# Re-dividing five PSUM banks between the row-maximum pass and the exponential pass of attention, with the bank-reuse waits of both passes rewritten

A Trainium2 kernel in raw Bass, reviewed for correctness before it was run.

## The reference

~~~python
import numpy as np
import jax
import jax.numpy as jnp
def _softmax(x, axis=-1):
    return jax.nn.softmax(x, axis=axis)
def _gelu(x):
    return jax.nn.gelu(x, approximate=True)
def _silu(x):
    return jax.nn.silu(x)
def _sigmoid(x):
    return jax.nn.sigmoid(x)
def _layernorm(x, axis=-1, eps=1e-05):
    m = jnp.mean(x, axis=axis, keepdims=True)
    v = jnp.var(x, axis=axis, keepdims=True)
    return (x - m) / jnp.sqrt(v + eps)
def _scatter_add(tgt, idx, src, axis=0):
    return tgt.at[idx].add(src)
def _segment_sum(src, seg, n):
    return jax.ops.segment_sum(src, seg, n)
kernel_name = 'mk_adaln_d1_jaxref_r8_812131'
def setup_inputs(seed: int=0):
    np.random.seed(seed)
    _w = jnp.asarray
    def _L0_attn_setup():
        import jax, jax.numpy as jnp
        import numpy as np
        DIM = 128
        HEADS = 16
        HEAD_DIM = DIM // HEADS
        def apply_rope(x):
            B, S, H, D = x.shape
            half = D // 2
            freqs = 1.0 / 10000.0 ** (jnp.arange(half, dtype=jnp.float32) / half)
            pos = jnp.arange(S, dtype=jnp.float32)
            angles = pos[:, None] * freqs[None, :]
            sin = jnp.sin(angles)[None, :, None, :]
            cos = jnp.cos(angles)[None, :, None, :]
            x1, x2 = (x[..., :half], x[..., half:])
            return jnp.concatenate([x1 * cos - x2 * sin, x1 * sin + x2 * cos], axis=-1)
        key = jax.random.key(seed)
        ks = jax.random.split(key, 5)
        x = jax.random.normal(ks[0], (2, 256, DIM), dtype=jnp.float32)
        s = 1.0 / np.sqrt(DIM)
        qkv_w = jax.random.uniform(ks[1], (3 * DIM, DIM), minval=-s, maxval=s, dtype=jnp.float32)
        qkv_b = jax.random.uniform(ks[2], (3 * DIM,), minval=-s, maxval=s, dtype=jnp.float32)
        proj_w = jax.random.uniform(ks[3], (DIM, DIM), minval=-s, maxval=s, dtype=jnp.float32)
        proj_b = jax.random.uniform(ks[4], (DIM,), minval=-s, maxval=s, dtype=jnp.float32)
        return {'x': x, 'qkv_w': qkv_w, 'qkv_b': qkv_b, 'proj_w': proj_w, 'proj_b': proj_b}
    _L0_attn_in = _L0_attn_setup()
    def _L0_ffn_setup():
        import jax, jax.numpy as jnp
        import numpy as np
        NUM_EXPERTS = 160
        TOP_K = 8
        ROUTED_SCALE = 2.5
        HIDDEN = 128
        INTER = 64
        key = jax.random.key(seed)
        ks = jax.random.split(key, 7)
        B, S = (1, 256)
        return {'hidden_states': jax.random.normal(ks[0], (B, S, HIDDEN), dtype=jnp.float32), 'router_w': jax.random.normal(ks[1], (NUM_EXPERTS, HIDDEN), dtype=jnp.float32) * 0.02, 'expert_bias': jnp.zeros((NUM_EXPERTS,), dtype=jnp.float32), 'w_gate': jax.random.normal(ks[2], (NUM_EXPERTS, INTER, HIDDEN), dtype=jnp.float32) * 0.02, 'w_down': jax.random.normal(ks[3], (NUM_EXPERTS, HIDDEN, INTER), dtype=jnp.float32) * 0.02, 'w_gate_shared': jax.random.normal(ks[4], (INTER, HIDDEN), dtype=jnp.float32) * 0.02, 'w_down_shared': jax.random.normal(ks[5], (HIDDEN, INTER), dtype=jnp.float32) * 0.02}
    _L0_ffn_in = _L0_ffn_setup()
    _L0_c = _w((lambda *s: np.random.randn(*s).astype(np.float32) * 0.05)(16, 128))
    _L0_wmod = _w((lambda *s: np.random.randn(*s).astype(np.float32) * 0.05)(128, 6 * 128) * 128 ** (-0.5))
    _d = {'L0_attn_x': _L0_attn_in['x'], 'L0_attn_qkv_w': _L0_attn_in['qkv_w'], 'L0_attn_qkv_b': _L0_attn_in['qkv_b'], 'L0_attn_proj_w': _L0_attn_in['proj_w'], 'L0_attn_proj_b': _L0_attn_in['proj_b'], 'L0_ffn_router_w': _L0_ffn_in['router_w'], 'L0_ffn_expert_bias': _L0_ffn_in['expert_bias'], 'L0_ffn_w_gate': _L0_ffn_in['w_gate'], 'L0_ffn_w_down': _L0_ffn_in['w_down'], 'L0_ffn_w_gate_shared': _L0_ffn_in['w_gate_shared'], 'L0_ffn_w_down_shared': _L0_ffn_in['w_down_shared'], 'L0_c': _L0_c, 'L0_wmod': _L0_wmod}
    _x0 = _d['L0_attn_x']
    _d['L0_attn_x'] = jax.random.normal(jax.random.fold_in(jax.random.key(seed), 1), (16, 512, 128), dtype=_x0.dtype)
    del _x0
    return _d
def reference(L0_attn_x, L0_attn_qkv_w, L0_attn_qkv_b, L0_attn_proj_w, L0_attn_proj_b, L0_ffn_router_w, L0_ffn_expert_bias, L0_ffn_w_gate, L0_ffn_w_down, L0_ffn_w_gate_shared, L0_ffn_w_down_shared, L0_c, L0_wmod):
    def _L0_attn_ref(x, qkv_w, qkv_b, proj_w, proj_b):
        import jax, jax.numpy as jnp
        import numpy as np
        DIM = 128
        HEADS = 16
        HEAD_DIM = DIM // HEADS
        def apply_rope(x):
            B, S, H, D = x.shape
            half = D // 2
            freqs = 1.0 / 10000.0 ** (jnp.arange(half, dtype=jnp.float32) / half)
            pos = jnp.arange(S, dtype=jnp.float32)
            angles = pos[:, None] * freqs[None, :]
            sin = jnp.sin(angles)[None, :, None, :]
            cos = jnp.cos(angles)[None, :, None, :]
            x1, x2 = (x[..., :half], x[..., half:])
            return jnp.concatenate([x1 * cos - x2 * sin, x1 * sin + x2 * cos], axis=-1)
        B, S, D = x.shape
        qkv = x @ qkv_w.T + qkv_b
        q, k, v = jnp.split(qkv, 3, axis=-1)
        q = q.reshape(B, S, HEADS, HEAD_DIM)
        k = k.reshape(B, S, HEADS, HEAD_DIM)
        v = v.reshape(B, S, HEADS, HEAD_DIM)
        q = apply_rope(q)
        k = apply_rope(k)
        scale = 1.0 / np.sqrt(HEAD_DIM)
        attn = jnp.einsum('bqhd,bkhd->bhqk', q, k) * scale
        mask = jnp.triu(jnp.ones((S, S), dtype=bool), k=1)
        attn = jnp.where(mask[None, None], -1000000000.0, attn)
        attn = jax.nn.softmax(attn, axis=-1)
        out = jnp.einsum('bhqk,bkhd->bqhd', attn, v).reshape(B, S, D)
        return out @ proj_w.T + proj_b
    def _L0_ffn_ref(hidden_states, router_w, expert_bias, w_gate, w_down, w_gate_shared, w_down_shared):
        import jax, jax.numpy as jnp
        import numpy as np
        NUM_EXPERTS = 160
        TOP_K = 8
        ROUTED_SCALE = 2.5
        HIDDEN = 128
        INTER = 64
        B, S, H = hidden_states.shape
        x = hidden_states.reshape(-1, H)
        T = x.shape[0]
        logits = x @ router_w.T + expert_bias[None, :]
        probs = jax.nn.sigmoid(logits)
        top_w, top_idx = jax.lax.top_k(probs, TOP_K)
        top_w = top_w / (jnp.sum(top_w, axis=-1, keepdims=True) + 1e-09)
        top_w = top_w * ROUTED_SCALE
        combine = jnp.zeros((T, NUM_EXPERTS), dtype=x.dtype)
        combine = combine.at[jnp.arange(T)[:, None], top_idx].set(top_w)
        h1 = jax.nn.silu(jnp.einsum('th,eih->eti', x, w_gate))
        h1w = h1 * combine.T[:, :, None]
        routed = jnp.einsum('eti,ehi->th', h1w, w_down)
        shared = jax.nn.silu(x @ w_gate_shared.T) @ w_down_shared.T
        return (routed + shared).reshape(B, S, H)
    x = L0_attn_x
    mod = (_silu(L0_c) @ L0_wmod).reshape(L0_c.shape[0], 6, 1, -1)
    sa, ca, ga, sb, cb, gb = (mod[:, 0], mod[:, 1], mod[:, 2], mod[:, 3], mod[:, 4], mod[:, 5])
    ga = (2 * (ga >= 0) - 1) * jnp.maximum(jnp.abs(ga), 0.25)
    gb = (2 * (gb >= 0) - 1) * jnp.maximum(jnp.abs(gb), 0.25)
    h = _layernorm(x, axis=-1) * (1 + ca) + sa
    x = x + ga * _L0_attn_ref(h, L0_attn_qkv_w, L0_attn_qkv_b, L0_attn_proj_w, L0_attn_proj_b)
    h = _layernorm(x, axis=-1) * (1 + cb) + sb
    x = x + gb * _L0_ffn_ref(h, L0_ffn_router_w, L0_ffn_expert_bias, L0_ffn_w_gate, L0_ffn_w_down, L0_ffn_w_gate_shared, L0_ffn_w_down_shared)
    return x
_drawn_inputs = setup_inputs
def setup_inputs(seed=0):
    import zlib
    import numpy as np
    out = dict(_drawn_inputs(seed))
    spreads = {'L0_ffn_expert_bias': (0.0, 0.8)}
    factors = {'L0_attn_qkv_w': 5.559,
     'L0_attn_qkv_b': 6.662,
     'L0_attn_proj_w': 4.401,
     'L0_attn_proj_b': 4.331,
     'L0_ffn_router_w': 8.0,
     'L0_ffn_w_gate': 8.0,
     'L0_ffn_w_down': 8.0,
     'L0_ffn_w_gate_shared': 8.0,
     'L0_ffn_w_down_shared': 8.0,
     'L0_c': 3.022,
     'L0_wmod': 2.897}
    for name, (base, spread) in spreads.items():
        noise = np.random.default_rng([zlib.crc32(name.encode()), seed]).standard_normal(out[name].shape)
        drawn = base * np.exp(spread * noise) if base else spread * noise
        out[name] = jnp.asarray(drawn.astype(out[name].dtype))
    for name, factor in factors.items():
        out[name] = (out[name] * factor).astype(out[name].dtype)
    return out
~~~

## The kernel before

This version passed the check below.

Parts that the change does not touch are left out, as marked.

~~~python
from contextlib import ExitStack
import concourse.bass as bass
import concourse.mybir as mybir
from concourse.alu_op_type import AluOpType as ALU
F32, BF16, I32, U32 = mybir.dt.float32, mybir.dt.bfloat16, mybir.dt.int32, mybir.dt.uint32
ACT = mybir.ActivationFunctionType
AX = mybir.AxisListType
P = 128
NB, S, D = 16, 512, 128
NT = S // P
H, HD = 16, 8
NE, TOPK, INTER = 160, 8, 64
NPAGE = NE + NB * S * TOPK // P
GRP = 4
NGRP = NPAGE // GRP
PCOL = -(-NPAGE // P)
SLOTS = 8
MAXROW = 48
Q_RUNS = ((0, (0, 0, 0)), (3, (1, 1)), (5, (2,)))
K_RUNS = ((0, (0, 1, 2)), (3, (0, 1)), (5, (0,)))
EPS = 1e-5
SCALE = 1.0 / HD ** 0.5
NEG = -3.0e38
WROW = INTER + D
TAKEN = float(2 ** 18)
TILES = 8
DEEP = 8
AHEAD = 4
SWITCH = 56
PUTS = 68
# ... lines 31 to 42 left out
def merge(*streams):
    timed = []
    for order, (steps, start, end, *lag) in enumerate(streams):
        share = (end - start) / len(steps)
        for k, step in enumerate(steps):
            for j, (name, f) in enumerate(step.items()):
                at = start + share * (k + 0.5 + j * (lag[0] if lag else 0.9) / max(len(step) - 1, 1))
                timed.append((at, order, k, j, {name: f}))
    return [t[-1] for t in sorted(timed, key=lambda t: t[:4])]
def run(eng_name, eng, steps):
# ... lines 53 to 55 left out
def build(nc, x, wts, brow, wexp, wds, const, constb, restb, out):
    with ExitStack() as ctx:
        def sb(name, shape, dt=F32):
            return ctx.enter_context(nc.sbuf_tensor(name, shape, dt))
        def sem(name):
            return ctx.enter_context(nc.semaphore(name))
        qd = nc.dram_tensor("q_stacks", (NB, 2, 64, 8 * S), BF16, kind="Internal").ap()
        kd = nc.dram_tensor("k_stacks", (NB, 2, 64, 8 * S), BF16, kind="Internal").ap()
        pages = nc.dram_tensor("pages", (NPAGE * P, D), F32, kind="Internal").ap()
        results = nc.dram_tensor("results", (NPAGE * P, D), F32, kind="Internal").ap()
        eb_d = nc.dram_tensor("eb_parts", (1, 3 * NE), BF16, kind="Internal").ap()
        ends_d = nc.dram_tensor("page_ends", (1, NB * NE), F32, kind="Internal").ap()
        table_d = nc.dram_tensor("page_table", (PCOL * P,), I32, kind="Internal").ap()
        nw = wts.shape[1]
        w_all = sb("w_all", [P, nw])
        col = {}
        at = 0
        for name, width in (("wq", D), ("wqr", D), ("wk", D), ("wkr", D), ("wv", D), ("wp", D), ("rw", NE),
                            ("wmod", 6 * D), ("cT", NB), ("wgs", INTER), ("bq", 1), ("bqr", 1), ("bk", 1),
                            ("bkr", 1), ("bp", 1), ("bv", 1)):
            col[name] = w_all[:, at:at + width]
            at += width
        assert at == nw
        eb_row = sb("eb_row", [1, NE])
        eb_part = sb("eb_part", [3, NE], BF16)
# ... lines 81 to 88 left out
        mask_w = cb_all[:, 6 * P:10 * P]
        masked = sb("masked", [P, 2, S], BF16)
        ones_row = sb("ones_row", [1, P])
        zero_row = sb("zero_row", [1, NE])
# ... lines 93 to 103 left out
        vh = sb("vh", [P, NB, S])
        qm = sb("qm", [P, 2, 2, S], BF16)
        km = sb("km", [P, 2, 2, S], BF16)
        qe = sb("qe", [P, 2, 2, S], BF16)
        ke = sb("ke", [P, 2, 2, S], BF16)
        prob = sb("prob", [P, 20, S])
        v_ext = sb("v_ext", [P, NT, H, 32])
        stat = sb("stat", [P, NT, 6])
# ... lines 112 to 129 left out
        onT, att = on_att[:, 0, :], on_att[:, 1, :]
        stat2 = sb("stat2", [P, NT, 6])
        mv2 = sb("mv2", [P, NT, 2])
        var2 = sb("var2", [P, NT])
        rstd2 = sb("rstd2", [P, NT])
        xn2 = sb("xn2", [P, NT, D])
        h2T = sb("h2T", [P, S])
        h2 = sb("h2", [P, NT, D])
        logit = sb("logit", [P, NT, NE])
        free_rows = sb("free_rows", [P, GRP, D])
        logit_cut = on_att[:, :, :].rearrange("p a t -> p (a t)")[:, 0:NT * NE].rearrange("p (t k) -> p t k", k=NE)
        chosen = sb("chosen", [P, NT, NE], BF16)
        v8 = sb("v8", [P, NT, TOPK])
        i8 = sb("i8", [P, NT, TOPK], U32)
        j8 = sb("j8", [P, NT, TOPK], U32)
        hit = sb("hit", [P, NT, TOPK, TOPK])
        pos8 = sb("pos8", [P, NT, TOPK])
        sg = sb("sg", [P, NT, TOPK])
        sg_sum = sb("sg_sum", [P, NT])
        pos_s = sb("pos_s", [P, NT * TOPK], U32)
        pos_all = sb("pos_all", [P, NB, NT * TOPK], U32)
        wts_all = sb("wts_all", [P, NB, NT * TOPK])
        step_p = sb("step_p", [P, 2, NE])
        place = xn2[:, :, :].rearrange("p t d -> p (t d)")[:, 0:2 * NE].rearrange("p (t k) -> p t k", k=NE)
        junk = on_att[:, :, :].rearrange("p a t -> p (a t)").bitcast(BF16)[:, 0:TOPK * NE] \
            .rearrange("p (k e) -> p k e", k=TOPK)
        page_bc = sb("page_bc", [P, 2, NE])
        rows = sb("rows", [1, 2, 2, NE])
        filled = sb("filled", [1, NE], BF16)
        fill = sb("fill", [1, NE])
        total = sb("total", [1, NE])
        newp_i = sb("newp_i", [1, NE], I32)
        newp = sb("newp", [1, NE])
        endp = sb("endp", [1, 2, NE])
        curd = sb("curd", [1, NE])
        bank = [ctx.enter_context(nc.psum_tensor(f"bank{i}", [P, 512], F32)) for i in range(8)]
        MX, ST, PV, MA, MB = bank[0:2], bank[2:5], bank[5], bank[6], bank[7]
        s_const, s_x, s_zero, s_set, s_zfill, s_rest = (
            sem(n) for n in ("s_const", "s_x", "s_zero", "s_set", "s_zfill", "s_rest"))
        s_modd, s_modp, s_moda = sem("s_modd"), sem("s_modp"), sem("s_moda")
        s_eb, s_ebd = sem("s_eb"), sem("s_ebd")
        pre_d = Events(sem("pre_d"), ["stats", "aggr", "var", "xn", "q_a", "q_b", "q", "k_a", "k_b", "k"])
        pre_g = Events(sem("pre_g"), ["rstd", "q_rest", "q_3", "k_rest", "k_3"])
        pre_a = Events(sem("pre_a"), ["hT", "q_1", "q_2", "k_1", "v", "k_2"])
        pre_p = Events(sem("pre_p"), ["T", "q_a", "q_b", "k_a", "k_b", "v"])
        s_store = {"q": sem("s_store_q"), "k": sem("s_store_k")}
        s_mxp, s_mxd = sem("s_mxp"), sem("s_mxd")
        fin_d = Events(sem("fin_d"), ["m1", "rest", "m2", "m3"])
        s_finp, s_fina, s_mstore = sem("s_finp"), sem("s_fina"), sem("s_mstore")
        s_ldm = [sem(f"s_ldm{c}") for c in range(4)]
        s_lde = [sem(f"s_lde{c}") for c in range(4)]
        s_exp, s_exa = sem("s_exp"), sem("s_exa")
        s_pv, s_ov, s_ot, s_rd, s_on, s_vx = (sem(n) for n in ("s_pv", "s_ov", "s_ot", "s_rd", "s_on", "s_vx"))
        post_p = Events(sem("post_p"), ["onT", "proj", "attT", "h2T", "log0", "log1", "cnt", "bc", "z0", "z1", "h2"])
        post_a = Events(sem("post_a"), ["onT", "att", "h2T", "h2T_keep", "log0", "log1", "sig", "bc", "h2"])
        post_d = Events(sem("post_d"), ["x1", "stats", "aggr", "var", "xn", "v8", "i8", "cut", "chosen",
                                        "w1", "w2", "w3", "w4", "w5", "total", "newp_i", "newp", "endp", "curd0", "jump", "filled", "fill",
                                        "curd1", "curd2", "open",
                                        "step0", "zs0", "place0", "pos0", "at0", "step1", "zs1", "place1", "pos1", "at1",
                                        "pos_s", "pos_all", "wts", "same"])
        post_g = Events(sem("post_g"), ["rstd", "hit", "four", "two", "wts"])
        s_scat = sem("s_scat")
        s_ends = sem("s_ends")
        s_tab, s_tabd, s_pos = sem("s_tab"), sem("s_tabd"), sem("s_pos")
        SETDONE = 7
        eb_all = logit[0:1, 0:2, :].rearrange("p t k -> p (t k)").bitcast(BF16)[:, 0:3 * NE]
        eb_cut = [eb_all[:, k * NE:(k + 1) * NE] for k in range(3)]
        eb_left = logit[0:1, 2, :]
        def plain_rows(e, n):
            for w, d in enumerate((qd, kd)):
                e.dma_start(d[bass.ds(n, 1), :, MAXROW:64].rearrange("o a r (g t) -> (r g) (o a) t", t=S),
                            rest_rows[:, w:w + 1, :].broadcast_to([P, 2, S])).then_inc(s_rest, 16)
        setup = [
# ... lines 203 to 227 left out
            {"act": lambda e: [e.wait_ge(s_const, 96),
                               e.activation(sig_c[:, :], col["cT"], ACT.Exp, scale=-1.0).then_inc(s_moda, 1)]},
            {"dve": lambda e: [e.wait_ge(s_moda, 1),
                               e.tensor_scalar(sig_c[:, :], sig_c[:, :], 1.0, None, ALU.add).then_inc(s_modd, 1),
# ... lines 232 to 235 left out
            {"pe": lambda e: [e.wait_ge(s_modd, 3),
                              [e.matmul(MA[:, j * NB:(j + 1) * NB], col["wmod"][:, j * D:(j + 1) * D], silu_c[:, :],
                                        start=True, stop=True) for j in range(6)],
                              e.matmul(MA[:, 6 * NB:6 * NB + 1], col["wp"], col["bv"],
                                       start=True, stop=True).then_inc(s_modp, 1)]},
            {"dve": lambda e: [
                e.wait_ge(s_modp, 1),
                e.tensor_copy(mod[:, :, :], MA[:, 0:6 * NB].rearrange("p (j n) -> p j n", n=NB)).then_inc(s_modd, 1),
                e.wait_ge(s_modd, 4),
                e.tensor_scalar(gsign[:, :, :], mod[:, 2::3, :], 0.0, 2.0, ALU.is_ge, ALU.mult).then_inc(s_modd, 1),
                e.tensor_scalar(gneg[:, :, :], mod[:, 2::3, :], -1.0, 0.25, ALU.mult, ALU.max).then_inc(s_modd, 1),
                e.wait_ge(s_modd, 6),
                e.tensor_tensor(gabs[:, :, :], mod[:, 2::3, :], gneg[:, :, :], ALU.max).then_inc(s_modd, 1),
                e.wait_ge(s_modd, 7),
                e.scalar_tensor_tensor(out=mod[:, 2::3, :], in0=gsign[:, :, :], scalar=-1.0, in1=gabs[:, :, :],
                                       op0=ALU.add, op1=ALU.mult).then_inc(s_modd, 1),
                e.tensor_scalar(mod[:, 1::3, :], mod[:, 1::3, :], 1.0, None, ALU.add).then_inc(s_modd, 1),
                e.tensor_scalar(bpv[:, :], MA[:, 6 * NB:6 * NB + 1], col["bp"], None, ALU.add).then_inc(s_modd, 1),
                e.wait_ge(s_modd, 10),
                e.tensor_scalar(ga_bp[:, :], mod[:, 2, :], bpv[:, 0:1], None, ALU.mult).then_inc(s_modd, 1),
# ... lines 256 to 268 left out
        MODDONE = 11
# ... lines 270 to 279 left out
        ZG = 4
        Z0 = (NE // GRP + S * TOPK // P // GRP) // ZG
        ZN = S * TOPK // P // GRP // ZG
# ... lines 283 to 290 left out
        def pre(n):
# ... lines 292 to 320 left out
            def tr(e):
# ... lines 322 to 326 left out
                for t in range(NT):
                    last = e.transpose(MA[:, t * P:(t + 1) * P], xn[:, t, :], ident)
                pre_p.done(last, "T")
            def modulate(e):
                pre_p.wait(e, "T", n)
                pre_a.done(e.activation(hT[:, :], MA[:, :], ACT.Identity, bias=mcol(0, n), scale=mcol(1, n)), "hT")
            steps.append({"dve": lambda e: norm(e, 0)})
            steps.append({"dve": lambda e: norm(e, 1), "pe": tr, "act": modulate})
            stores = []
            for w, prev in (("q", None), ("k", "q")):
                def proj_a(e, w=w, prev=prev):
                    if prev is None:
                        pre_a.wait(e, "hT", n)
                    else:
                        pre_d.wait(e, prev + "_b", n)
                    pre_p.done(e.matmul(MA[:, :], col["w" + w], hT[:, :], start=True, stop=True), w + "_a")
                def rope_a(e, w=w):
                    pre_p.wait(e, w + "_a", n)
                    if w == "k":
                        pre_d.wait(e, "q", n)
                    pre_d.done(e.scalar_tensor_tensor(out=rot_a[:, :], in0=MA[:, :], scalar=col["b" + w], in1=cosT,
                                                      op0=ALU.add, op1=ALU.mult), w + "_a")
                def proj_b(e, w=w):
                    pre_d.wait(e, w + "_a", n)
                    pre_p.done(e.matmul(MA[:, :], col["w" + w + "r"], hT[:, :], start=True, stop=True), w + "_b")
                def rope_b(e, w=w):
                    pre_p.wait(e, w + "_b", n)
                    pre_d.done(e.scalar_tensor_tensor(out=rot_b[:, :], in0=MA[:, :], scalar=col["b" + w + "r"],
                                                      in1=sinT, op0=ALU.add, op1=ALU.mult), w + "_b")
                def turned(e, w=w):
                    pre_d.wait(e, w + "_b", n)
                    pre_g.wait(e, "k_rest" if w == "q" else "q_rest", n - 1 if w == "q" else n)
                    pre_d.done(e.tensor_tensor(full[:, :], rot_a[:, :], rot_b[:, :], ALU.add), w)
                def part1(e, w=w):
# ... lines 361 to 363 left out
                def rest1(e, w=w):
                    pre_a.wait(e, w + "_1", n)
                    pre_g.wait(e, "k_3" if w == "q" else "q_3", n - 1 if w == "q" else n)
                    pre_g.done(e.tensor_tensor(rest[:, :], full[:, :], part[w][:, 0, :], ALU.subtract),
                               w + "_rest")
# ... lines 369 to 375 left out
                def store(e, w=w):
                    pre_g.wait(e, w + "_3", n)
                    stacks = (qd if w == "q" else kd)[bass.ds(n, 1)].rearrange("o a r (g t) -> (o a) r g t", t=S)
                    for first, parts in (Q_RUNS if w == "q" else K_RUNS):
                        m = len(parts)
                        for par in range(2):
                            dst = stacks[par, first * 8:(first + m) * 8].rearrange("(s r) g t -> (r g) s t", s=m)
                            src = part[w][par * 64:(par + 1) * 64, parts[0]:parts[0] + (1 if w == "q" else m), :]
                            e.dma_start(dst, src.broadcast_to([64, m, S]) if w == "q" and m > 1 else src) \
                             .then_inc(s_store[w], 16)
                steps.append({"pe": proj_a, "dve": rope_a})
# ... lines 387 to 389 left out
                stores.append({"sp": store})
            def v_proj(e):
                pre_d.wait(e, "k_b", n)
                for t in range(NT):
                    last = e.matmul(MA[:, t * P:(t + 1) * P], hT[:, t * P:(t + 1) * P], col["wv"],
                                    start=True, stop=True)
                pre_p.done(last, "v")
            def v_keep(e):
                pre_p.wait(e, "v", n)
                pre_a.done(e.activation(vh[:, bass.ds(n, 1), :].rearrange("p o t -> p (o t)"), MA[:, :],
                                        ACT.Identity), "v")
            steps.insert(len(steps) - 1, {"pe": v_proj, "act": v_keep})
            steps = steps[:8] + stores[0:1] + steps[8:] + stores[1:2]
            return steps
        UNITS = 10
        def unit_half(u, pieces):
            if u >= 8:
                return [(0,) + pieces[2][0], (1,) + pieces[2][1]]
            return [(u // 4,) + p for p in pieces[u % 4 // 2]]
        MAX_PIECES = (((3, 0),), ((2, 0), (0, 3 * P)), ((1, 0), (1, 2 * P)))
        EXP_PIECES = (((0, 0),), ((1, 0), (3, 3 * P)), ((2, 0), (2, 2 * P)))
        def max_loads(n, quads):
            def load(e, c):
                if c == 0:
                    wait(e, s_rest, 32 * (n + 1))
                for w in "qk":
                    wait(e, s_store[w], 16 * 6 * (n + 1))
                wait(e, s_mxp, n * 4 * UNITS + (c - 1) * UNITS)
                e.dma_start(qm[:, c % 2, :, :].rearrange("p h t -> p (h t)"), stack(qd, n, c)).then_inc(s_ldm[c], 16)
                e.dma_start(km[:, c % 2, :, :].rearrange("p h t -> p (h t)"), stack(kd, n, c)).then_inc(s_ldm[c], 16)
            return [{"sp": lambda e, c=c: load(e, c)} for c in quads]
        def max_unit(n, g):
            c, u = divmod(g, UNITS)
            par = 1 - u % 2
            rows_ = slice(64 * par, 64 * par + 64)
            pieces = unit_half(u, MAX_PIECES)
            def begin(e):
                if u == 0:
                    e.wait_ge(s_ldm[c], 32 * (n + 1))
                wait(e, s_mxd, n * 4 * UNITS + g - 1)
            def product(e, k):
                h, i, c0 = pieces[k]
                last = e.matmul(MX[g % 2][:, c0:c0 + (i + 1) * P], qm[rows_, c % 2, h, i * P:(i + 1) * P],
                                km[rows_, c % 2, h, 0:(i + 1) * P], start=True, stop=True, skip_group_check=True)
                if k == len(pieces) - 1:
                    last.then_inc(s_mxp, 1)
            def reduce(e):
                e.wait_ge(s_mxp, n * 4 * UNITS + g + 1)
                if g == 0:
                    fin_d.wait(e, "rest", n - 1)
                for h, i, c0 in pieces:
                    last = e.tensor_tensor_reduce(
                        out=masked[:, g % 2, c0:c0 + (i + 1) * P], in0=MX[g % 2][:, c0:c0 + (i + 1) * P],
                        in1=mask_w[:, S - (i + 1) * P:S], scale=1.0, scalar=NEG, op0=ALU.add, op1=ALU.max,
                        accum_out=rmax[:, par, 2 * c + h, i:i + 1])
                last.then_inc(s_mxd, 1)
            return begin, product, len(pieces), reduce
        def max_end(n):
            def split(e):
                flat = rmax[:, :, :, :].rearrange("p a h i -> p (a h i)")
                e.wait_ge(s_mxd, (n + 1) * 4 * UNITS)
                wait(e, s_finp, n)
                fin_d.done(e.tensor_scalar(rmax_part[:, 0, :], flat, -1.0, None, ALU.mult), "m1")
                fin_d.wait(e, "m1", n)
                fin_d.done(e.scalar_tensor_tensor(out=rmax_rest[:, :], in0=flat, scalar=-1.0,
                                                  in1=rmax_part[:, 0, :], op0=ALU.mult, op1=ALU.subtract), "rest")
                fin_d.wait(e, "rest", n)
                fin_d.done(e.tensor_copy(rmax_part[:, 1, :], rmax_rest[:, :]), "m2")
                fin_d.wait(e, "m2", n)
                fin_d.done(e.tensor_tensor(rmax_part[:, 2, :], rmax_rest[:, :], rmax_part[:, 1, :],
                                           ALU.subtract), "m3")
            ma_b = MA[:, :].bitcast(BF16)
            def turn(e):
                fin_d.wait(e, "m3", n)
                pre_a.wait(e, "v", min(n + 1, NB - 1))
                for j in range(3):
                    last = e.transpose(ma_b[0:64, j * P:(j + 1) * P], rmax_part[:, j, :], identb)
                last.then_inc(s_finp, 1)
            def keep(e):
                e.wait_ge(s_finp, n + 1)
                wait(e, s_mstore, 32 * n)
                e.activation(rmax_T[:, :], ma_b[0:64, 0:3 * P], ACT.Identity).then_inc(s_fina, 1)
            def store(e):
                wait(e, s_fina, n + 1)
                for par in range(2):
                    dst = qd[bass.ds(n, 1), par].rearrange("o r t -> (o r) t")[MAXROW:MAXROW + 3, :]
                    e.dma_start(dst.rearrange("r (g t) -> g r t", t=P),
                                rmax_T[32 * par:32 * par + 32, :].rearrange("g (r t) -> g r t", t=P)) \
                     .then_inc(s_mstore, 16)
            return split, turn, keep, store
        def stack(d, n, c):
            return d[bass.ds(n, 1)].rearrange("o a r t -> (o a r) t")[:, 2 * c * S:(2 * c + 2) * S]
        def exp_place(h, par, j):
            if j == 2:
                return 8 + par, 2 * P * h
            return (0 if j == 0 else 4) + 2 * h + par, 3 * P if j == 3 else 0
        def exp_loads(n, quads):
            def load(e, c):
                wait(e, s_mstore, 32 * (n + 1))
                wait(e, s_exp, n * 4 * UNITS + (c - 1) * UNITS)
                e.dma_start(qe[:, c % 2, :, :].rearrange("p h t -> p (h t)"), stack(qd, n, c)).then_inc(s_lde[c], 16)
                e.dma_start(ke[:, c % 2, :, :].rearrange("p h t -> p (h t)"), stack(kd, n, c)).then_inc(s_lde[c], 16)
            return [{"sp": lambda e, c=c: load(e, c)} for c in quads]
        def exp_unit(n, g):
            c, u = divmod(g, UNITS)
            par = u % 2
            rows_ = slice(64 * par, 64 * par + 64)
            pieces = unit_half(u, EXP_PIECES)
            prev = 3 if g >= 3 else g + 4 * UNITS - max(k for k in range(4 * UNITS) if k % 3 == g % 3)
            def begin(e):
                if u == 0:
                    e.wait_ge(s_lde[c], 32 * (n + 1))
                wait(e, s_exa, n * 4 * UNITS + g - prev + 1)
            def product(e, k):
                h, j, c0 = pieces[k]
                e.matmul(ST[g % 3][:, c0:c0 + S - j * P], ke[rows_, c % 2, h, j * P:(j + 1) * P],
                         qe[rows_, c % 2, h, j * P:S], start=(k == 0), stop=True, skip_group_check=True)
            def hide(e, pick, at):
                m, gap = len(pieces), pieces[-1][2]
                out_ = ST[g % 3][:, at:at + P // 2] if m == 1 else \
                    ST[g % 3][:, 0:2 * gap].rearrange("p (m q) -> p m q", m=2)[:, :, at:at + P // 2] if 2 * gap <= S else \
                    ST[g % 3][:, 0:S].rearrange("p (m q) -> p m q", q=P)[:, 0::3, at:at + P // 2]
                over = late[rows_, 0:P // 2]
                if m == 2:
                    over = over.rearrange("p (m q) -> p m q", m=1).broadcast_to([P // 2, 2, P // 2])
                return e.matmul(out_, pick[rows_, :], over, start=False, stop=True, skip_group_check=True)
            def step(e, k):
                if k < len(pieces):
                    product(e, k)
                elif k == len(pieces):
                    hide(e, pick_lo, 0)
                else:
                    hide(e, pick_hi, P // 2).then_inc(s_exp, 1)
            def expo(e):
                e.wait_ge(s_exp, n * 4 * UNITS + g + 1)
                if u == 0:
                    wait(e, s_pv, 4 * n + c - 1)
                slot = (c % 2) * UNITS + exp_place(pieces[0][0], par, pieces[0][1])[0]
                e.activation(prob[:, slot, :], ST[g % 3][:, :], ACT.Exp, scale=SCALE).then_inc(s_exa, 1)
            return begin, step, len(pieces) + 2, expo
        def pair(*units):
            def pe(e):
                for begin, product, _, _ in units:
                    begin(e)
                    product(e, 0)
                for k in range(1, 4):
                    for _, product, n, _ in units:
                        if k < n:
                            product(e, k)
            return pe
        def attend(q):
            n, c = divmod(q, 4)
            def vx(e):
                wait(e, s_pv, 4 * (n - 1) + c + 1)
                if n == 0:
                    e.wait_ge(s_zero, 2)
                pre_a.wait(e, "v", n)
                e.activation(v_ext[:, :, 4 * c:4 * c + 4, 0:HD],
                             vh[:, bass.ds(n, 1), :].rearrange("p o (t h d) -> p (o t) h d", t=NT, d=HD)
                             [:, :, 4 * c:4 * c + 4, :], ACT.Identity).then_inc(s_vx, 1)
            def product(e, j):
                e.wait_ge(s_exa, n * 4 * UNITS + c * UNITS + (6, 8, 10, 8)[j])
                if j == 0:
                    e.wait_ge(s_vx, 4 * n + c + 1)
                    wait(e, s_on, 4 * n + c)
                for g in range(4):
                    u, c0 = exp_place(g // 2, g % 2, j)
                    last = e.matmul(PV[32 * g:32 * g + 32, j * P:S], v_ext[:, j, 4 * c + g, :],
                                    prob[:, (c % 2) * UNITS + u, c0:c0 + S - j * P],
                                    start=(j == 0), stop=(j == 2), skip_group_check=True)
                if j == 2:
                    last.then_inc(s_pv, 1)
            def take(e):
                e.wait_ge(s_pv, 4 * n + c + 1)
                wait(e, s_ot, 4 * n + c - 1)
                e.activation(oT[:, c % 2, :], PV[:, :], ACT.Identity).then_inc(s_ov, 1)
            def turn(e):
                e.wait_ge(s_ov, 4 * n + c + 1)
                for t in range(NT):
                    last = e.transpose(PV[:, t * P:(t + 1) * P], oT[:, c % 2, t * P:(t + 1) * P], ident)
                last.then_inc(s_ot, 1)
            def norm(e):
                heads = PV[:, :].rearrange("p (t g d) -> p t g d", t=NT, g=4)
                e.wait_ge(s_ot, 4 * n + c + 1)
                wait(e, s_on, 4 * n + c)
# ... lines 575 to 584 left out
        LAG = 0
        def core(i):
            nm = i + 1 if 0 <= i + 1 < NB else None
            steps = []
            todo_m = list(range(4 * UNITS)) if nm is not None else []
            todo_e = [(q, u) for q in range(4 * i - 1, 4 * i + 3) if 0 <= q < 4 * NB for u in range(UNITS)]
            alone = max(len(todo_m) - len(todo_e), 0)
            split = max_end(nm)[0] if nm is not None else None
            while todo_m or todo_e:
                gm, ge = [], []
                if todo_m:
                    gm, todo_m = todo_m[:2], todo_m[2:]
                if todo_e and 4 * UNITS - len(todo_m) > alone:
                    ge, todo_e = todo_e[:2], todo_e[2:]
                behind = [attend(q - 1)[u - LAG:u - LAG + 2] if u >= LAG else []
                          for q, u in ge[:1] if q > 0]
                behind = behind[0] if behind else []
                if gm:
                    units = [max_unit(nm, g) for g in gm]
                    steps.append({"pe": pair(*units), "dve": lambda e, us=units: [u[3](e) for u in us]})
                    for g in gm:
                        if g in (UNITS + 1, 2 * UNITS + 1):
                            steps.extend(max_loads(nm, [g // UNITS + 1]))
                    if not todo_m:
                        steps.append({"dve": split})
                steps += behind[0:1]
                if ge:
                    units = [exp_unit(q // 4, q % 4 * UNITS + u) for q, u in ge]
                    steps.append({"pe": pair(*units), "act": lambda e, us=units: [u[3](e) for u in us]})
                steps += behind[1:2]
# ... lines 615 to 630 left out
        def post(n):
            steps = []
            P_, A_, D_, G_ = post_p, post_a, post_d, post_g
            def on_turn(e):
                e.wait_ge(s_on, 4 * (n + 1))
                A_.wait(e, "h2", n - 1)
                for t in range(NT):
                    last = e.transpose(MB[:, t * P:(t + 1) * P], onorm[:, t, :], ident)
                P_.done(last, "onT")
            def on_keep(e):
                P_.wait(e, "onT", n)
                D_.wait(e, "at1", n - 1)
                A_.done(e.activation(onT, MB[:, :], ACT.Identity), "onT")
            steps.append({"pe": on_turn, "act": on_keep})
            def proj(e):
                A_.wait(e, "onT", n)
                P_.done(e.matmul(MB[:, :], col["wp"], onT, start=True, stop=True), "proj")
            def gate(e):
                P_.wait(e, "proj", n)
                A_.done(e.activation(att, MB[:, :], ACT.Identity, bias=ga_bp[:, bass.ds(n, 1)],
                                     scale=mcol(2, n)), "att")
            steps.append({"pe": proj, "act": gate})
            def att_turn(e):
                A_.wait(e, "att", n)
                for t in range(NT):
                    last = e.transpose(MB[:, t * P:(t + 1) * P], att[:, t * P:(t + 1) * P], ident)
                P_.done(last, "attT")
            def residual(e):
                P_.wait(e, "attT", n)
                D_.done(e.tensor_tensor(seq(n), seq(n), MB[:, :].rearrange("p (t d) -> p t d", d=D), ALU.add), "x1")
            def measure(e):
                D_.wait(e, "x1", n)
# ... lines 663 to 683 left out
            def turn(e):
                D_.wait(e, "xn", n)
                for t in range(NT):
                    last = e.transpose(MB[:, t * P:(t + 1) * P], xn2[:, t, :], ident)
                P_.done(last, "h2T")
            def modulate(e):
                P_.wait(e, "h2T", n)
                A_.done(e.activation(h2T[:, :], MB[:, :], ACT.Identity, bias=mcol(3, n), scale=mcol(4, n)), "h2T")
                wait(e, s_vx, 4 * (n + 1))
                A_.done(e.activation(vh[:, bass.ds(n, 1), :].rearrange("p o t -> p (o t)"), MB[:, :],
                                     ACT.Identity, bias=mcol(3, n), scale=mcol(4, n)), "h2T_keep")
            steps.append({"dve": lambda e: norm(e, 0)})
            steps += [{"dve": lambda e: norm(e, 1)}, {"pe": turn, "act": modulate}]
            for half in range(2):
                def route(e, half=half):
                    A_.wait(e, "h2T_keep" if half == 0 else "log0", n)
                    if n == 0 and half == 0:
                        e.wait_ge(s_ebd, 32)
                    for k in range(2):
                        t = 2 * half + k
                        e.matmul(MB[:, k * NE:(k + 1) * NE], onesb[0:3, :], eb_part[:, :], start=True, stop=False)
                        last = e.matmul(MB[:, k * NE:(k + 1) * NE], h2T[:, t * P:(t + 1) * P], col["rw"],
                                        start=False, stop=True)
                    P_.done(last, f"log{half}")
                def route_keep(e, half=half):
# ... lines 709 to 711 left out
                    A_.done(e.activation(logit[:, 2 * half:2 * half + 2, :],
                                         MB[:, 0:2 * NE].rearrange("p (t k) -> p t k", k=NE), ACT.Identity),
                            f"log{half}")
                steps.append({"pe": route, "act": route_keep})
            def top(e, half):
                if half == 0:
                    A_.wait(e, "log1", n)
                for t in (2 * half, 2 * half + 1):
                    last = e.max(v8[:, t, :], logit[:, t, :])
                if half == 1:
                    D_.done(last, "v8")
# ... lines 723 to 895 left out
        def gate_step(q):
# ... lines 897 to 905 left out
            def mm(e):
# ... lines 907 to 910 left out
                e.wait_ge(s_gbd, q + 2)
                e.matmul(MA[:, :], ones_sq, hT[:, :], start=True, stop=True).then_inc(s_gbp, 1)
            def take(e):
                if q == 0:
                    e.wait_ge(s_mxp, NB * 4 * UNITS)
                e.wait_ge(s_gbp, q + 1)
                half, at = divmod(4 * q, 8)
# ... lines 918 to 922 left out
        SH_UP, SH_DOWN = bank[0:2], [bank[2:4], [bank[4], bank[6]]]
        def shared():
            up_steps, down_steps = [], []
            for m in range(NB // 2):
                b = m % 2
                def up(e, m=m, b=b):
                    if m == 0:
                        e.wait_ge(s_mxd, NB * 4 * UNITS)
                        e.wait_ge(s_gba, 4)
                    post_a.wait(e, "h2T_keep", 2 * m + 1)
# ... lines 933 to 937 left out
                def act(e, m=m, b=b):
                    e.wait_ge(s_shu, m + 1)
                    wait(e, s_shd, m - 1)
                    e.activation(hs[b][:, :], SH_UP[b][:, :], ACT.Silu).then_inc(s_sha, 1)
                def scale(e, m=m, b=b):
                    if m == 0:
                        e.wait_ge(s_gba, 4)
# ... lines 945 to 969 left out
        HALF, SHARE = 17, 18
# ... lines 971 to 1020 left out
        LAST = NB - 1
# ... lines 1022 to 1055 left out
        TX, GT, YP = bank[0:2], bank[2:4], [bank[4:6], bank[6:8]]
        def b_rows(d, G):
            return d[bass.ds(G * GRP * P, GRP * P), :].rearrange("(p q) d -> p (q d)", q=GRP)
        def b_load(e, k):
# ... lines 1060 to 1063 left out
            for g in range(4):
                G = 4 * k + g
# ... lines 1066 to 1238 left out
def kernel(L0_attn_x, L0_attn_qkv_w, L0_attn_qkv_b, L0_attn_proj_w, L0_attn_proj_b, L0_ffn_router_w,
# ... lines 1240 to 1264 left out
    const = np.concatenate([cos, sin, np.eye(P), np.tile(np.arange(NE), (P, 1)), page_no], axis=1).astype(np.float32)
    r, c = np.arange(P)[:, None], np.arange(P)[None, :]
    pick_lo = np.tile(np.eye(P // 2, P), (2, 1))
# ... lines 1268 to 1274 left out
    constb = np.concatenate([np.eye(P), (r < c) + TAKEN * (r == c), np.ones((P, P)), pick_lo, np.roll(pick_lo, P // 2, axis=1), np.tile(late, (2, 1)),
# ... lines 1276 to 1281 left out
    ins = [nc.dram_tensor(k, v.shape, mybir.dt.from_np(v.dtype), kind="ExternalInput").ap()
           for k, v in arrays.items()]
    out = nc.dram_tensor("out", (NB, S, D), F32, kind="ExternalOutput").ap()
# ... lines 1285 to 1287 left out
~~~

## The change

The row-maximum pass gets three PSUM banks instead of two, so that TensorE can run one more unit ahead of the VectorE reductions. The exponential pass gives up one bank and alternates between two. The reuse distance `prev`, with its correction where 40 units do not divide by three, moves from `exp_unit` to `max_unit`. The reduction takes a wait on its own counter, because its scratch `masked` still has only two slots.

~~~diff
--- before.py
+++ after.py
@@ -162,9 +162,9 @@
         newp = sb("newp", [1, NE])
         endp = sb("endp", [1, 2, NE])
         curd = sb("curd", [1, NE])
         bank = [ctx.enter_context(nc.psum_tensor(f"bank{i}", [P, 512], F32)) for i in range(8)]
-        MX, ST, PV, MA, MB = bank[0:2], bank[2:5], bank[5], bank[6], bank[7]
+        MX, ST, PV, MA, MB = bank[0:3], bank[3:5], bank[5], bank[6], bank[7]
         s_const, s_x, s_zero, s_set, s_zfill, s_rest = (
             sem(n) for n in ("s_const", "s_x", "s_zero", "s_set", "s_zfill", "s_rest"))
         s_modd, s_modp, s_moda = sem("s_modd"), sem("s_modp"), sem("s_moda")
         s_eb, s_ebd = sem("s_eb"), sem("s_ebd")
@@ -422,25 +422,27 @@
             c, u = divmod(g, UNITS)
             par = 1 - u % 2
             rows_ = slice(64 * par, 64 * par + 64)
             pieces = unit_half(u, MAX_PIECES)
+            prev = 3 if g >= 3 else g + 4 * UNITS - max(k for k in range(4 * UNITS) if k % 3 == g % 3)
             def begin(e):
                 if u == 0:
                     e.wait_ge(s_ldm[c], 32 * (n + 1))
-                wait(e, s_mxd, n * 4 * UNITS + g - 1)
+                wait(e, s_mxd, n * 4 * UNITS + g - prev + 1)
             def product(e, k):
                 h, i, c0 = pieces[k]
-                last = e.matmul(MX[g % 2][:, c0:c0 + (i + 1) * P], qm[rows_, c % 2, h, i * P:(i + 1) * P],
+                last = e.matmul(MX[g % 3][:, c0:c0 + (i + 1) * P], qm[rows_, c % 2, h, i * P:(i + 1) * P],
                                 km[rows_, c % 2, h, 0:(i + 1) * P], start=True, stop=True, skip_group_check=True)
                 if k == len(pieces) - 1:
                     last.then_inc(s_mxp, 1)
             def reduce(e):
+                wait(e, s_mxd, n * 4 * UNITS + g - 1)
                 e.wait_ge(s_mxp, n * 4 * UNITS + g + 1)
                 if g == 0:
                     fin_d.wait(e, "rest", n - 1)
                 for h, i, c0 in pieces:
                     last = e.tensor_tensor_reduce(
-                        out=masked[:, g % 2, c0:c0 + (i + 1) * P], in0=MX[g % 2][:, c0:c0 + (i + 1) * P],
+                        out=masked[:, g % 2, c0:c0 + (i + 1) * P], in0=MX[g % 3][:, c0:c0 + (i + 1) * P],
                         in1=mask_w[:, S - (i + 1) * P:S], scale=1.0, scalar=NEG, op0=ALU.add, op1=ALU.max,
                         accum_out=rmax[:, par, 2 * c + h, i:i + 1])
                 last.then_inc(s_mxd, 1)
             return begin, product, len(pieces), reduce
@@ -494,22 +496,21 @@
             c, u = divmod(g, UNITS)
             par = u % 2
             rows_ = slice(64 * par, 64 * par + 64)
             pieces = unit_half(u, EXP_PIECES)
-            prev = 3 if g >= 3 else g + 4 * UNITS - max(k for k in range(4 * UNITS) if k % 3 == g % 3)
             def begin(e):
                 if u == 0:
                     e.wait_ge(s_lde[c], 32 * (n + 1))
-                wait(e, s_exa, n * 4 * UNITS + g - prev + 1)
+                wait(e, s_exa, n * 4 * UNITS + g - 1)
             def product(e, k):
                 h, j, c0 = pieces[k]
-                e.matmul(ST[g % 3][:, c0:c0 + S - j * P], ke[rows_, c % 2, h, j * P:(j + 1) * P],
+                e.matmul(ST[g % 2][:, c0:c0 + S - j * P], ke[rows_, c % 2, h, j * P:(j + 1) * P],
                          qe[rows_, c % 2, h, j * P:S], start=(k == 0), stop=True, skip_group_check=True)
             def hide(e, pick, at):
                 m, gap = len(pieces), pieces[-1][2]
-                out_ = ST[g % 3][:, at:at + P // 2] if m == 1 else \
-                    ST[g % 3][:, 0:2 * gap].rearrange("p (m q) -> p m q", m=2)[:, :, at:at + P // 2] if 2 * gap <= S else \
-                    ST[g % 3][:, 0:S].rearrange("p (m q) -> p m q", q=P)[:, 0::3, at:at + P // 2]
+                out_ = ST[g % 2][:, at:at + P // 2] if m == 1 else \
+                    ST[g % 2][:, 0:2 * gap].rearrange("p (m q) -> p m q", m=2)[:, :, at:at + P // 2] if 2 * gap <= S else \
+                    ST[g % 2][:, 0:S].rearrange("p (m q) -> p m q", q=P)[:, 0::3, at:at + P // 2]
                 over = late[rows_, 0:P // 2]
                 if m == 2:
                     over = over.rearrange("p (m q) -> p m q", m=1).broadcast_to([P // 2, 2, P // 2])
                 return e.matmul(out_, pick[rows_, :], over, start=False, stop=True, skip_group_check=True)
@@ -524,9 +525,9 @@
                 e.wait_ge(s_exp, n * 4 * UNITS + g + 1)
                 if u == 0:
                     wait(e, s_pv, 4 * n + c - 1)
                 slot = (c % 2) * UNITS + exp_place(pieces[0][0], par, pieces[0][1])[0]
-                e.activation(prob[:, slot, :], ST[g % 3][:, :], ACT.Exp, scale=SCALE).then_inc(s_exa, 1)
+                e.activation(prob[:, slot, :], ST[g % 2][:, :], ACT.Exp, scale=SCALE).then_inc(s_exa, 1)
             return begin, step, len(pieces) + 2, expo
         def pair(*units):
             def pe(e):
                 for begin, product, _, _ in units:
~~~

## The check

The check is the build for the chip, then a run in the instruction-level simulator with its race detector on. The run must end, and the outputs must be finite and agree with the reference within bounds. The ways it can end:

A. it passes
B. a data race: two accesses to the same memory (SBUF, PSUM or DRAM) that nothing orders, a PSUM bank conflict among them
C. a semaphore race: a wait that different increments can meet, or an increment or clear that is not ordered with a wait and can change what the wait sees
D. deadlock or hang: instructions wait on each other for ever, whether the build finds the cycle, the simulator stops, or the run times out
E. NaN or inf turns up in an output or on the way
F. wrong values: finite, but they differ from the reference by more than the check allows
G. a read of memory that was never written or still holds another tile's data, or an access out of bounds
H. the build refuses the kernel: no space, an operand or instruction that the hardware rules do not allow, or a check of the builder such as low-precision accumulation
I. the chip stops the program with an error

## The review, before the run

**MX banks, TensorE writes against VectorE reads.** Unit g writes `MX[g % 3]` and `begin` waits `s_mxd >= 40n + g - prev + 1`.
- For g >= 3, `prev` is 3. The wait is 40n+g-2, which means the reduction of g-3 has ended, and that was the last reader of the bank.
- At the sample boundary 40 % 3 = 1, so the last users of banks 0, 1 and 2 are units 39, 37 and 38.
- g=0 has prev 1 and waits 40n, so unit 39 is done. g=1 has prev 4 and waits 40n-2, so unit 37 is done. g=2 has prev 4 and waits 40n-1, so unit 38 is done. All three are exact.
- For n=0 the first three values are zero or negative. They go through the same `wait` helper that the old exp code used with such values.

**Row tiles on one bank.** Units g and g+3 now use opposite 64-row halves of the PE array on the same bank. The PSUM page of the Trainium skill says that concurrent row tiles on one bank and quadrant collide. The `s_mxd` wait puts a whole reduction between them. The two units of a pair use different banks.

**ST banks, TensorE writes against ScalarE reads.** `begin` waits `s_exa >= 40n + g - 1`, so units through g-2 are done, and g-2 was the last user of `ST[g % 2]`. 40 is even, so the parity carries over samples. All five ST references changed: product, three forms in `hide`, and `expo`. The pieces still fill 512 columns (512, 384+128, 256+256). `start=(k == 0)` still clears the bank once per unit.

**masked.** Reductions g and g-2 write the same slot. Formerly the order came through TensorE, whose `begin` waited for g-2. The new `begin` proves only g-3. The added `wait(e, s_mxd, n * 4 * UNITS + g - 1)` proves g-2 directly.

**rmax.** Addresses are unique within a sample. Between samples the `fin_d.wait(e, "rest", n - 1)` at g=0 still stands.

**Counts.** `s_mxp`, `s_mxd`, `s_exp` and `s_exa` still rise by one per unit from one engine each. Both units of a pair have equally many pieces, so increments stay in unit order. Load waits on `s_mxp` and `s_exp` guard only operand buffers read by TensorE and remain valid.

**Deadlock.** The max wait on TensorE is weaker, except at g=0. There it is 40n, which the old pair already required through g=1.
- The exp wait is stronger, except at g=0. For k >= 1, pair (2k, 2k+1) now needs expo(2k-1), where before it needed expo(2k-2).
- Those two sit next to each other in one ScalarE step. The later one needs only `s_exp` from the previous TensorE pair, so no new cycle arises, whatever lag the merge uses.
- The VectorE wait looks back at its own earlier instruction.

**Other users of the five banks.** `SH_UP` takes banks 0 and 1 after `e.wait_ge(s_mxd, NB * 4 * UNITS)` on TensorE. `SH_DOWN` takes banks 2, 3 and 4.
- Bank 2 is now a max bank, and that same full wait covers it, since down matmuls follow the first up on TensorE.
- The down guards on banks 3 and 4 are in lines not shown. Formerly bank 2 held exp unit 39 of the last sample, so any correct guard for the first down already needed all 640 exponentials. That suffices for the new layout.
- `TX` and `GT` come in the later page phase.

**First reads and numerics.** Each reduction reads only columns its own matmuls wrote. Arithmetic, masks and accumulation flags are unchanged. No SBUF or PSUM is added.

**Least trusted place.** It is the handover of banks 3 and 4 to `SH_DOWN`, whose down guards are not shown. A second, smaller doubt is an order that used to come for free from the tighter `s_mxd` wait on TensorE. The only one found is `masked`, and it has its own wait now.

Chances: A 0.90, B 0.04, C 0.01, D 0.02, E 0.005, F 0.01, G 0.005, H 0.005, I 0.005.

Forecast: A

## The result

The version passed the check. It also gave the right result on a Trainium2 chip.

## An earlier try

An earlier version of this change failed with a data race:

~~~text
RaceCondition: Single-core race (core 0)
WRITE(masked) without proper synchronization with prior op WRITE(masked) which is DVE instruction #53, but this WRITE is only synchronized with DVE instructions through #52.
Prior Instruction I-21498 : DVE TENSOR_TENSOR_REDUCE_ADD_MAX wait:S[s_mxp]>=2 out=[dt.bfloat16@masked_set+512:[[1024, 128], [1, 512]], dt.float32@rmax_set+3:[[64, 128], [1, 1]]] in=[dt.float32@bank1_set:[[512, 128], [1, 512]], dt.bfloat16@cb_all_set+768:[[1280, 128], [1, 512]], -300000000000000000000000000000000000000, 1] isa_opcode=174 verify=True op_name=TENSOR_TENSOR_REDUCE_ADD_MAX rd1_en=True subdim=0 shape=CustomDveShape.TTSS imm2=0.0 row=1 perf_max=0 stateful=False 
Current Instruction I-21503 : DVE TENSOR_TENSOR_REDUCE_ADD_MAX wait:S[s_mxp]>=4 out=[dt.bfloat16@masked_set+512:[[1024, 128], [1, 384]], dt.float32@rmax_set+2:[[64, 128], [1, 1]]] in=[dt.float32@bank0_set:[[512, 128], [1, 384]], dt.bfloat16@cb_all_set+896:[[1280, 128], [1, 384]], -300000000000000000000000000000000000000, 1] isa_opcode=174 verify=True op_name=TENSOR_TENSOR_REDUCE_ADD_MAX rd1_en=True subdim=0 shape=CustomDveShape.TTSS imm2=0.0 row=1 perf_max=0 stateful=False 
~~~

From that version to this one:

~~~diff
--- before.py
+++ after.py
@@ -429,18 +429,19 @@
                     e.wait_ge(s_ldm[c], 32 * (n + 1))
                 wait(e, s_mxd, n * 4 * UNITS + g - prev + 1)
             def product(e, k):
                 h, i, c0 = pieces[k]
                 last = e.matmul(MX[g % 3][:, c0:c0 + (i + 1) * P], qm[rows_, c % 2, h, i * P:(i + 1) * P],
                                 km[rows_, c % 2, h, 0:(i + 1) * P], start=True, stop=True, skip_group_check=True)
                 if k == len(pieces) - 1:
                     last.then_inc(s_mxp, 1)
             def reduce(e):
+                wait(e, s_mxd, n * 4 * UNITS + g - 1)
                 e.wait_ge(s_mxp, n * 4 * UNITS + g + 1)
                 if g == 0:
                     fin_d.wait(e, "rest", n - 1)
                 for h, i, c0 in pieces:
                     last = e.tensor_tensor_reduce(
                         out=masked[:, g % 2, c0:c0 + (i + 1) * P], in0=MX[g % 3][:, c0:c0 + (i + 1) * P],
                         in1=mask_w[:, S - (i + 1) * P:S], scale=1.0, scalar=NEG, op0=ALU.add, op1=ALU.max,
                         accum_out=rmax[:, par, 2 * c + h, i:i + 1])
                 last.then_inc(s_mxd, 1)
~~~

## Which parts matter

Each of these was run through the same check:

- the change without its part at lines 426 to 432 (from `def begin(e):`) of the kernel before: read memory that it had not written, or went out of bounds ("RuntimeError: Attempt to read data for psum tensor bank2 (id: 3) accessed memory that's uninitialized")
- the change without its part at lines 509 to 528 (from `out_ = ST[g % 3][:, at:at + P // 2] if m == 1 else \`) of the kernel before: was refused by the build ("IndexError: list index out of range /   line 55, in run: step[eng_name](eng) /   line 539, in pe: product(e, k)")

## Why

**What the runs settle.** The printed version passed the build and the simulator with its race detector. The earlier try raced on `masked`, and the single added `wait` in `reduce` cured that. Each run with a part left out failed on a bank index.

**masked.** This scratch has two slots, `masked[:, g % 2, ...]`, while the banks now rotate over three. Before the change, `begin` waited `n * 4 * UNITS + g - 1` on `s_mxd`. The reduction of unit g, by waiting for that unit's products on `s_mxp`, therefore inherited that reduction g-2 was done.

With three banks `begin` proves only g-3 for g >= 3. In the report of the earlier try, the prior write waits `S[s_mxp]>=2`, which is n=0, g=1: bank1, 512 columns, one piece `(3, 0)`. The current write waits `S[s_mxp]>=4`, which is g=3: bank0 and 384 columns, the first piece of `((2, 0), (0, 3 * P))`.

TensorE's `begin` for g=3 waits 3-3+1 = 1, so only reduction 0 is proven, and the detector says "only synchronized with DVE instructions through #52". Both instructions are on VectorE, so the detector did not take program order as enough.

The new line `wait(e, s_mxd, n * 4 * UNITS + g - 1)` asks for 2 at g=3, which covers reduction 1. At g=0 of a later sample it asks for 40n-1, which covers unit 38, the last writer of slot 0.

**MX banks.** Inside a sample `prev` is 3, and the wait 40n+g-2 shows that the reader of unit g-3 has ended. The rotation restarts with g = 0 at each sample, and forty is not a multiple of three. The last users of banks 0, 1 and 2 are units 39, 37 and 38, and the waits 40n, 40n-2 and 40n-1 cover exactly those.

With `prev` fixed at 3, g=0 would wait 40n-2, which proves reductions only through unit 37, while unit 39 was the last in `MX[0]`. Whether some other wait would still have ordered them depends on lines left out; not run.

**ST banks.** The wait `n * 4 * UNITS + g - 1` on `s_exa` proves the activation of g-2, the last reader of `ST[g % 2]`. Forty is even, so no correction is needed across samples. Keeping the old bound of g-2 (from `prev` = 3) would prove only g-3 and could leave the bank's reader in flight; not run.

**Indices changed together.** Without the part from `def begin(e):`, products go to `MX[g % 2]` while `reduce` reads `MX[g % 3]`. Unit 2 is the first to read `MX[2]`, which nothing has written, and the run reports `bank2` uninitialised. Without the part from `out_ = ST[g % 3]`, an index of 2 meets a list of two banks, and the build stops with `IndexError`. These two runs speak to indices; they do not test the waits.

**Handover to the later phases.** `SH_UP` and `SH_DOWN` take banks 0 to 4 and 6. The first `up` waits `s_mxd, NB * 4 * UNITS`, so all reductions out of bank 2 are over. The guards on banks 3 and 4 are in lines left out. The passing run shows that they suffice under the check, but not which line does it.

**Not settled.** No run varied either `begin` wait alone. Whether the `masked` race would have changed any output is unknown: no printed line reads `masked`. No timing is shown.

## On a chip

The result states that this version was also right on a Trainium2 chip; other timings stay open. The Trainium skill's page on PSUM says that a collision on one bank and quadrant, between two engines or between two row tiles of TensorE, is not arbitrated; units g and g+3 of a sample use opposite row halves of the PE array and write one bank, and by the code the `s_mxd` wait keeps them apart. Whether the earlier try would have gone wrong on a chip rests on nothing shown.

## The review in hindsight

The forecast was right. The deciding step was under masked: "The new `begin` proves only g-3. The added `wait(e, s_mxd, n * 4 * UNITS + g - 1)` proves g-2 directly." That is the fault the earlier try showed and the line that removed it, found by asking which orders the looser TensorE wait no longer gave for free.

The sample-boundary count (units 39, 37 and 38 as last users) and the check that all five `ST` references moved also stand. The runs with a part left out bear out that the indices have to move together. The handover of banks 3 and 4 was named as the least trusted place because its down guards were not printed, and the passing run reported no race there. No real flaw shows.

## What to carry to other kernels

When a buffer gets more slots and the wait that guards it is loosened, list every other buffer that relied on the old, tighter wait; for a scratch with fewer slots, check which wait still orders the reuse, and add one where none does. Same-engine writes count here too: the race detector refused two VectorE writes to one scratch slot that only program order separated. When the trip count is not a multiple of the slot count and the rotation restarts, work out the last user of each slot at the boundary. Change every index of a rotated buffer together, because a reader on another modulus than its writer can read a bank that nothing wrote.
